# A change to a kernel

A Trainium2 kernel in raw Bass. Each change is traced through the code before it is run; then its result is given, and at the end why.

## The kernel

This version passes the check below. Parts that the changes do not touch are left out, as marked.

~~~python
from contextlib import ExitStack, contextmanager
import math
import concourse.bass as bass
import numpy as np
from concourse import mybir
F32 = mybir.dt.float32
BF16 = mybir.dt.bfloat16
I32 = mybir.dt.int32
ALU = mybir.AluOpType
ACT = mybir.ActivationFunctionType
AX = mybir.AxisListType
P = 128
# ... lines 13 to 17 left out
GB = 4
GT = GB * P
GRP = TOK // GT
# ... lines 21 to 38 left out
        self.engine, self.sem, self.count = engine, sem, 0
# ... lines 40 to 43 left out
class Memory:
    def __init__(self, nc, ctx):
        self.nc, self.ctx = nc, ctx
    def sb(self, name, shape, dt=F32):
        return self.ctx.enter_context(self.nc.sbuf_tensor(name, shape, dt))
    def psum(self, name, shape, dt=F32):
        return self.ctx.enter_context(self.nc.psum_tensor(name, shape, dt))
# ... lines 51 to 69 left out
                def normalize(g):
                    act.wait_ge(n.bias_ready, g + 1)
                    for j in range(BY_ACT):
                        ins = act.activation(n.out(g)[:, j, :], st.x[:, g * GB + j, :], ACT.Identity, bias=n.bias[:, g, j:j + 1],
                                             scale=n.rstd[:, g, j:j + 1])
                    ins.then_inc(n.norm_ready, 1)
# ... lines 76 to 91 left out
                def normalize(g):
                    dve.wait_ge(n.bias_ready, g + 1)
                    for j in range(BY_ACT, GB):
                        ins = dve.tensor_scalar(n.out(g)[:, j, :], st.x[:, g * GB + j, :], n.rstd[:, g, j:j + 1], n.bias[:, g, j:j + 1],
                                                ALU.mult, ALU.add)
                    ins.then_inc(scaled, 1)
# ... lines 98 to 174 left out
        self.ident = mem.sb("ident", [P, P])
# ... lines 176 to 196 left out
def load_table(act, c, func):
    act.activation(c.warm[:, :], c.ones[:, 0:1], func)
# ... lines 199 to 204 left out
        mem = Memory(nc, ctx)
        self.columns = columns
        self.c, self.src, self.dst, self.dst_ch, self.gain, self.shift = c, src, dst, dst_ch, gain, shift
        self.combined, self.router, self.ready, self.banks = combined, router, ready, banks
# ... lines 209 to 212 left out
        self.bias = mem.sb(name + "_bias", [P, GRP, GB])
        self.norm = mem.sb(name + "_norm", [P, 3, GB, D]) if dst is None else None
        self.pt = [mem.psum(f"{name}_pt{n}", [P, GB, P]) for n in range(banks)] if dst_ch is not None and not borrowed else None
# ... lines 216 to 231 left out
    def statistics(self, dve, link, g):
        if self.combined:
            dve.wait_ge(self.gate_ready, g + 1)
            link(combine_group(dve, self.combined, self.gate[:, g % 3, :, :], self.rows(g), link))
        for j in range(GB):
            ins = dve.bn_stats(self.stats[:, g, j, :], self.src[:, g * GB + j, :])
        link(ins)
        for j in range(GB):
            ins = dve.bn_aggr(self.mv[:, g, j, :], self.stats[:, g, j, :])
        ins.then_inc(self.stats_ready, 1)
    def root(self, pool, link, g):
        pool.wait_ge(self.stats_ready, g + 1)
        r = self.rstd[:, g, :]
        link(pool.tensor_scalar(r, self.mv[:, g, :, 1], LN_EPS, None, ALU.add))
        pool.tensor_tensor(r, r, self.c.minus_half[:, :], ALU.pow).then_inc(self.rstd_ready, 1)
# ... lines 247 to 250 left out
    def normalize(self, act, g):
        act.wait_ge(self.bias_ready, g + 1)
        if self.dst is None and g >= 3:
            act.wait_ge(self.turned, g - 2)
        for j in range(GB):
            ins = act.activation(self.out(g)[:, j, :], self.src[:, g * GB + j, :], ACT.Identity, bias=self.bias[:, g, j:j + 1],
                                 scale=self.rstd[:, g, j:j + 1])
        ins.then_inc(self.norm_ready, 1)
# ... lines 259 to 291 left out
def layer_norm(nc, c, name, src, dst, dst_ch=None, gain=None, shift=None, combined=None, fetch=(), fetched=None, router=None,
               ready=(), spent=(), landed=None, blank=(), columns=None):
    AHEAD = 2
# ... lines 295 to 361 left out
def norm_and_norm(nc, c, st, second, columns, cent, score, fetch, fetched, ready, ffn, ffn_fetched, landed):
    E = cent.shape[1]
    with ExitStack() as ctx:
        mem = Memory(nc, ctx)
# ... lines 366 to 369 left out
        bias = mem.sb("n2_bias", [P, GRP, GB])
# ... lines 371 to 373 left out
        pt = [mem.psum(f"n2_pt{n}", [P, GB, P]) for n in range(2)]
        spare = mem.psum("n2_spare", [P, P])
        logits = mem.psum("n2_logits", [P, BLK, E])
# ... lines 377 to 379 left out
        with phase(nc, names, spent=landed) as (block, _, sems):
# ... lines 381 to 391 left out
            def _(dve):
                link = Chain(dve, dve_step)
                def statistics(g):
                    dve.wait_ge(gate_ready, g + 1)
                    link(combine_group(dve, st, gate[:, g % 3, :, :], rows(g), link))
                    for j in range(GB):
                        ins = dve.bn_stats(stats[:, g, j, :], st.x[:, g * GB + j, :])
                    link(ins)
                    for j in range(GB):
                        ins = dve.bn_aggr(mv[:, g, j, :], stats[:, g, j, :])
                    ins.then_inc(stats_ready, 1)
# ... lines 403 to 473 left out
            def _(act):
# ... lines 475 to 479 left out
                def normalize(g):
                    act.wait_ge(bias_ready, g + 1)
                    for j in range(GB):
                        ins = act.activation(st.xn[:, g * GB + j, :], st.x[:, g * GB + j, :], ACT.Identity, bias=bias[:, g, j:j + 1],
                                             scale=first[:, g, j:j + 1])
                    ins.then_inc(norm_ready, 1)
# ... lines 486 to 501 left out
def experts(nc, c, st, name, src_ch, w_tok, n_exp, chunks, func, w1, w2, b1=None, w3=None, b2=None, residual=None, ready=(), spent=(),
# ... lines 503 to 508 left out
    with ExitStack() as ctx:
        mem = Memory(nc, ctx)
        act_out = mem.sb(name + "_act", [P, 2, GT]) if gated else None
        hidden = mem.sb(name + "_hidden", [P, 2, chunks, GT])
# ... lines 513 to 516 left out
        py = [mem.psum(f"{name}_py{k}", [P, GB, D]) for k in range(2)]
# ... lines 518 to 521 left out
        if choice:
            logits, gate_b = choice
# ... lines 524 to 535 left out
        with phase(nc, [name + "_" + n for n in names], GRP // G, spent=list(spent) + (first.sems + second.sems if closing else [])) as (block, i, sems):
# ... lines 537 to 547 left out
            def _(pe):
# ... lines 549 to 574 left out
                def bias(g):
# ... lines 576 to 752 left out
HEADS = 4
HD = 32
# ... lines 755 to 772 left out
def project(nc, c, st, m, w3, taps, w_gates, fetch, fetched, sent):
# ... lines 774 to 780 left out
    with ExitStack() as ctx:
        mem = Memory(nc, ctx)
# ... lines 783 to 792 left out
        pt = mem.psum("gp_ptri", [P, HEADS, SG, P])
# ... lines 794 to 796 left out
        with nc.allow_non_contiguous_dma(reason="128 biases, one to a partition"), phase(nc, names) as (block, _, sems):
# ... lines 798 to 884 left out
            def _(dve):
                link = Chain(dve, dve_step)
                def add_lag(t, n, lag):
# ... lines 888 to 891 left out
                    late = lag if t == 0 else 0
                    to = chunk(n, t)[:, :, late:]
# ... lines 894 to 934 left out
            def _(sp):
                for to, what in fetch:
                    sp.dma_start(to, what).then_inc(fetched, 16)
# ... lines 938 to 954 left out
        E = self.E = experts
# ... lines 956 to 963 left out
        self.weight = mem.sb(name + "_weight", [P, 2, BLK])
# ... lines 965 to 980 left out
        E, wide, S = self.E, BLK * self.E, len(self.size)
# ... lines 982 to 988 left out
        self.logits = early.rearrange("p (b e) -> p b e", e=E)
# ... lines 990 to 1023 left out
def recur(nc, c, st, m, w_o, norm_w, inv, eps, fetch, fetched, r, gate_b, sent_sems):
    with ExitStack() as ctx:
        mem = Memory(nc, ctx)
# ... lines 1027 to 1039 left out
        py = mem.psum("gr_py", [P, SG, P])
# ... lines 1041 to 1048 left out
        E = r.E
        with nc.allow_non_contiguous_dma(reason="biases beside an expert's weights"), phase(nc, names) as (block, _, sems):
# ... lines 1051 to 1060 left out
            def _(sp):
                for t in range(CH):
                    if t == 2:
                        for to, what in fetch:
                            sp.dma_start(to, what).then_inc(fetched, 16)
# ... lines 1066 to 1183 left out
            def _(act):
                def save_tokens(t):
# ... lines 1186 to 1189 left out
                    act.activation(v_tok[:, t % 2, :, :], py[:, :, :], ACT.Copy).then_inc(tok_saved, 1)
# ... lines 1191 to 1193 left out
                def squares(t):
                    act.wait_ge(mixed, t + 1)
                    act.activation(square[:, :, :], o[:, t % 2, :, :], ACT.Square, scale=HD ** -0.5).then_inc(squared, 1)
                def root(t):
                    act.wait_ge(power_sum, t + 1)
                    act.activation(power[:, t % 2, :], power[:, t % 2, :], ACT.Sqrt, bias=eps[:, 0:1]).then_inc(root_ready, 1)
                def save_back(t):
                    act.wait_ge(back_ready, t + 1)
                    act.activation(by_seq[:, :, t, :], py[:, :, :].rearrange("p g (j i) -> p (g j) i", i=CHUNK), ACT.Copy,
                                   scale=norm_w[:, 0:1]).then_inc(back_saved, 1)
# ... lines 1204 to 1224 left out
            def _(dve):
# ... lines 1226 to 1251 left out
                def scale(t):
# ... lines 1253 to 1399 left out
        with phase(nc, names) as (block, _, (out_ready, out_saved_act, out_saved_dve)):
            banks = [px, py, pu, po] + ps
            @block.tensor
            def _(pe):
                for n in range(8):
                    for i in range(4):
                        b = 4 * n + i
                        ins = pe.matmul(banks[n][:, i, :], m.q_ch[:, b * P:(b + 1) * P], w_o[:, :], start=True, stop=True)
                    ins.then_inc(out_ready, 1)
            @block.scalar
            def _(act):
                for n in range(0, 8, 2):
                    act.wait_ge(out_ready, n + 1)
                    act.activation(st.s[:, 4 * n:4 * n + 4, :], banks[n][:, :, :], ACT.Copy).then_inc(out_saved_act, 1)
            @block.vector
            def _(dve):
                for n in range(1, 8, 2):
                    dve.wait_ge(out_ready, n + 1)
                    dve.tensor_copy(st.s[:, 4 * n:4 * n + 4, :], banks[n][:, :, :]).then_inc(out_saved_dve, 1)
class HeadState:
# ... lines 1420 to 1434 left out
    def pairs(self, a):
# ... lines 1436 to 1438 left out
        for s in range(4):
            mine = slice(row * s, row * s + row)
            found += [(self.wo[mine, :], a["L0_ffn_Wo"].rearrange("g d s c -> s (g d) c")[s])]
            for to, name in ((self.bq, "bq"), (self.bk, "bk"), (self.bv, "bv")):
                found.append((to[mine, 0:1], a["L0_ffn_" + name].rearrange("g d s -> (g d) s")[:, s:s + 1]))
        return found
def layers01(nc, c, st, a, landed, band, gathered, scattered, sent_sems, returned):
    E, F = 8, 256
    U = E * F // P
    with ExitStack() as ctx:
        mem = Memory(nc, ctx)
        r = TopTwo(mem, *(nc.dram_tensor("l0x_" + n, (TopTwo.ROWS, D), F32, kind="Internal").ap() for n in ("sent", "made")))
# ... lines 1451 to 1453 left out
        heads_fetched, ffn_fetched, x_fetched, gates_fetched = (
            ctx.enter_context(nc.semaphore("l0_" + n)) for n in ("heads_fetched", "ffn_fetched", "x_fetched", "gates_fetched"))
        with ExitStack() as inner:
# ... lines 1457 to 1481 left out
            layer_norm(nc, c, "l0n1", st.g, st.xn, st.xnt, router=(gw, r.logits, "p b e -> p b e"),
                       ready=((gates_fetched, 16 * len(gates)),), columns=columns)
            ffn = [(r.all[:, :, n * F:(n + 1) * F], a["L0_ffn_" + w].rearrange("p (e f) x -> p e (f x)", f=F // P)) for n, w in enumerate(("W1", "W2"))]
            ffn += [(r.all[:, :, 2 * F + f], a["L0_ffn_b1"].rearrange("p (e f) -> p f e", f=F // P)[:, f, :]) for f in range(F // P)]
            ffn.append((r.all[:, :, 2 * F + F // P:], a["L0_ffn_b2"].unsqueeze(0).to_broadcast([P, E, D])))
# ... lines 1487 to 1490 left out
        mem = Memory(nc, ctx)
# ... lines 1492 to 1507 left out
        with ExitStack() as inner:
            mem = Memory(nc, inner)
            norm1 = Norm(nc, inner, c, "norm1", st.x, st.xn, st.xnt, combined=st, router=(next_gw, score, "p b e -> p e b"),
                         ready=(next_ready,), banks=1, borrowed=True)
            sent_experts(nc, c, st, mem, r, columns, (a["L0_ffn_ln2_g"], a["L0_ffn_ln2_b"]), (ffn_fetched, 16 * len(ffn)), sent_sems,
                         a["x"], x_fetched, next_fetch,
                         next_fetched, (w_b[:, :, :], w_c[:, :, :, :]), norm1, returned, spent=[ffn_fetched, x_fetched, gates_fetched])
        mem = Memory(nc, ctx)
# ... lines 1516 to 1519 left out
        made = nc.dram_tensor("l1x_made", (TOK, D), F32, kind="Internal").ap()
        layer1(nc, c, st, (w_in, taps, conv_b, w_b, w_c, w_out), next_ready, (w1, w3, w2), ffn, next_ffn_fetched, score, sent, made, band,
               gathered, scattered, landed, [next_fetched, next_ffn_fetched])
def sent_experts(nc, c, st, mem, r, columns, closing, ready, sent_sems, x_in, x_fetched, fetch, fetched, blank, norm1, returned, spent):
    PAIRS = r.tiles // 2
    RING = 4
# ... lines 1526 to 1532 stand in the diff
    xt = mem.sb("l0x_xt", [P, 3, 2 * P])
    w = mem.sb("l0x_w", [P, RING, 2, r.SIZE])
    bias = w[:, :, :, 2 * F * P:]
    hidden = mem.sb("l0x_hidden", [P, 2, 2, F, P])
    y = mem.sb("l0x_y", [P, RING, 2, D])
    part_sum = mem.sb("l0x_part_sum", [P, 2, GB, P])
    stats = mem.sb("l0x_stats", [P, GRP, GB, 6])
# ... lines 1540 to 1547 stand in the diff
        loaded = [ctx.enter_context(nc.semaphore(f"l0x_loaded{n}")) for n in range(RING)]
        stored = [ctx.enter_context(nc.semaphore(f"l0x_stored{n}")) for n in range(RING)]
        with phase(nc, ["l0x_" + n for n in names], spent=spent + loaded + stored + norm1.sems) as (block, _, sems):
            (turned, xt_saved, w_copied, up_ready, relu_act, relu_dve, y_ready, y_saved, blanked, summed, acc_ready, stats_ready,
             rstd_ready, centre_ready, normed, n_turned, gate_made, gate_taken, dve_step, pool_step) = sems
            def tiles_of(dram, i):
# ... lines 1554 to 1559 stand in the diff
                return j == 0 or i % 4 != 1
            def act_relus(pairs):
                return sum(F for i in range(pairs) for j in range(2) if by_act(i, j))
            def dve_relus(pairs):
                return 2 * F * pairs - act_relus(pairs)
            @block.sync
            def _(sp):
# ... lines 1567 to 1573 left out
                def store(i):
                    sp.wait_ge(y_saved, i + 1)
# ... lines 1576 to 1578 left out
                for i in range(PAIRS + 3):
                    if i + RING < PAIRS:
                        load(i + RING)
                    if 12 <= i < 12 + GRP:
                        part = group(i - 12)
                        sp.dma_start(st.x[:, part, :], x_in[:, part, :]).then_inc(x_fetched, 16)
                    if i == 12 + GRP:
                        for n in range(2):
                            sp.dma_start(norms[:, n:n + 1], closing[n][0:1, :].rearrange("o d -> d o")).then_inc(x_fetched, 16)
                        sp.wait_ge(blanked, len(blank))
                    if 0 <= i - 13 - GRP < len(fetch):
                        to, what = fetch[i - 13 - GRP]
                        sp.dma_start(to, what).then_inc(fetched, 16)
                    if i >= 3:
                        store(i - 3)
            @block.tensor
            def _(pe):
                def turn(i):
                    pe.wait_ge(loaded[i % RING], 16 * (i // RING + 1))
# ... lines 1598 to 1604 stand in the diff
                    pe.wait_ge(w_copied, i + 1)
                    if i >= 2:
                        pe.wait_ge(relu_act, act_relus(i - 1))
# ... lines 1608 to 1614 stand in the diff
                    pe.wait_ge(relu_act, act_relus(i + 1))
                    pe.wait_ge(relu_dve, dve_relus(i + 1))
                    if i >= 2:
# ... lines 1618 to 1647 stand in the diff
                for i in range(PAIRS + 1):
                    if i < PAIRS:
                        up(i)
                    if i + 2 < PAIRS:
# ... lines 1652 to 1674 stand in the diff
                        act.wait_ge(y_ready, i - 1)
                    for j in range(2):
# ... lines 1677 to 1683 stand in the diff
                    for j in range(GB):
                        ins = act.activation(st.g[:, g * GB + j, :], st.g[:, g * GB + j, :], ACT.Identity, bias=centre[:, g, 0, j:j + 1],
                                             scale=rstd[:, g, 0, j:j + 1])
                    ins.then_inc(normed, 1)
                def normalize_next(g):
                    act.wait_ge(centre_ready, g + 3)
                    for j in range(GB):
# ... lines 1691 to 1711 stand in the diff
                        normalize_next(x - 1)
                    if x + 1 < GRP:
                        make_gate(x + 1)
                    if x >= 1:
                        norm1.save_ch(act, x - 1)
            @block.vector
            def _(dve):
# ... lines 1719 to 1721 left out
                AHEAD = 8
                regs = [[dve.alloc_register(f"l0x_e{k}_{n}") for n in range(AHEAD)] for k in range(2)]
                mine = {}
                def read_experts(first):
                    some = regs[first // AHEAD % 2][:min(AHEAD, r.tiles - first)]
                    dve.load(some, numbers[0:1, first:first + len(some)])
                    for n, reg in enumerate(some):
                        mine[first + n] = dve.snap(reg, min_val=0, max_val=r.E - 1)
                def copy_weights(i):
                    if i >= RING:
                        dve.wait_ge(y_saved, i - RING + 1)
# ... lines 1733 to 1735 left out
                            read_experts(t)
                        ins = dve.tensor_copy(w[:, i % RING, j, :], r.all[:, bass.ds(mine[t], 1), :].rearrange("p o x -> p (o x)"))
                    ins.then_inc(w_copied, 1)
                def relu(i):
                    for j in range(2):
# ... lines 1741 to 1759 stand in the diff
                    for j in range(GB):
                        b = g * GB + j
                        ins = dve.scalar_tensor_tensor(st.g[:, b, :], st.xn[:, b, :], r.weight[:, 1, b:b + 1], part_sum[:, g % 2, j, :],
                                                       ALU.mult, ALU.add)
                    ins.then_inc(summed, 1)
                def statistics(g):
                    dve.wait_ge(summed, 2 * g + 2)
                    for j in range(GB):
                        ins = dve.bn_stats(stats[:, g, j, :], st.g[:, g * GB + j, :])
                    link(ins)
                    for j in range(GB):
                        ins = dve.bn_aggr(moments[:, g, 0, j, :], stats[:, g, j, :])
                    if g >= 2:
                        link(ins)
                    else:
                        ins.then_inc(stats_ready, 1)
                def centring(x):
                    dve.wait_ge(rstd_ready, x + 3)
                    part = sides(x)
                    dve.scalar_tensor_tensor(centre[:, x + 2, part, :], moments[:, x + 2, part, :, 0], -1.0, rstd[:, x + 2, part, :],
                                             ALU.mult, ALU.mult).then_inc(centre_ready, 1)
# ... lines 1781 to 1787 stand in the diff
                        ins = dve.bn_stats(norm1.stats[:, g, j, :], st.x[:, g * GB + j, :])
                    link(ins)
                    for j in range(GB):
                        ins = dve.bn_aggr(moments[:, g + 2, 1, j, :], norm1.stats[:, g, j, :])
                    ins.then_inc(stats_ready, 1)
# ... lines 1793 to 1795 left out
                for i in range(PAIRS + 1):
                    if i + 2 < PAIRS:
                        copy_weights(i + 2)
                    if i < PAIRS:
# ... lines 1800 to 1807 stand in the diff
                        centring(x - 1)
                    if x + 2 < GRP:
                        statistics(x + 2)
                    if 0 <= x < GRP:
                        add_mixer(x)
                norm1.save_logits(dve)
            @block.gpsimd
            def _(pool):
# ... lines 1816 to 1822 left out
                def bring(b):
                    for k, to in enumerate((st.g, st.xn)):
                        pool.indirect_dma_start(to[:, b, :], None, r.made[0:r.tiles_of(r.set_of(b)).stop * r.TILE, :], bass.IndirectOffsetOnAxis(r.slot[:, k, b:b + 1], 0))\
                            .then_inc(returned[b // GB], 16)
# ... lines 1827 to 1829 left out
                def root(x):
                    pool.wait_ge(stats_ready, x + 3)
                    part = sides(x)
                    v = rstd[:, x + 2, part, :]
                    link(pool.tensor_scalar(v, moments[:, x + 2, part, :, 1], LN_EPS, None, ALU.add))
                    half = c.minus_half[:, :].unsqueeze(1).to_broadcast([P, part.stop - part.start, GB])
                    pool.tensor_tensor(v, v, half, ALU.pow).then_inc(rstd_ready, 1)
                def rows_back(s):
                    all_stored(stored_by[s])
                    pool.wait_ge(sent_sems[s], 32 * r.size[s])
# ... lines 1840 to 1859 stand in the diff
    SCALE = HD ** -0.5
    ALL = BATCH * QUADS
    PAIRS = 2 * ALL
    LAG = 5
# ... lines 1864 to 1890 left out
    with ExitStack() as ctx:
        mem = Memory(nc, ctx)
# ... lines 1893 to 1911 left out
        with phase(nc, names, spent=[fetched]) as (block, _, sems):
# ... lines 1913 to 1920 left out
            def _(sp):
                for t in range(CH):
                    sp.dma_start(mine(t), lanes(t)).then_inc(tri_loaded, 16)
                for to, what in gates:
                    sp.dma_start(to, what).then_inc(gates_fetched, 16)
# ... lines 1926 to 1953 left out
            def _(pe):
# ... lines 1955 to 1989 left out
                def turns(n):
                    if x_turn[n]:
                        pe.wait_ge(px_free, x_turn[n])
                    if n < ALL:
                        pe.wait_ge(max_ready, 4 * n + 4)
                        for t in range(2):
                            ins = pe.transpose(px[:, 0, t * P:(t + 1) * P], peak[:, n % 4, t, :, :].rearrange("p g c -> p (g c)"),
                                               c.ident[:, :])
# ... lines 1998 to 2038 left out
            def _(act):
                act.wait_ge(fetched, count)
                def mask(n):
# ... lines 2042 to 2047 left out
                    act.activation(qk[:, b % 2, s, :, :], raw[:, b % 2, :, :], ACT.Identity, bias=spot[:, after:after + 1],
                                   scale=own[:, s:s + 1]).then_inc(qk_saved, 1)
                def exp(n):
# ... lines 2051 to 2053 left out
                    for j in range(2):
                        act.activation(prob[:, (n // 2) % 2, 2 * (n % 2) + j, :, :].rearrange("p t s -> p (t s)"),
                                       pst[(2 * n + j) % 3][:, :, :].rearrange("p t s -> p (t s)"), ACT.Exp, scale=SCALE).then_inc(exp_ready, 1)
# ... lines 2057 to 2063 left out
                def save_flip(b):
                    act.wait_ge(pz_ready, z_turn["flip", b] + 1)
                    act.activation(zt[:, :], pz[:, 0, :], ACT.Identity, bias=bv[:, 0:1]).then_inc(pz_free, 1)
# ... lines 2067 to 2081 left out
            def _(dve):
                dve.wait_ge(fetched, count)
                link = Chain(dve, recip_ready)
                def highest(m, j):
# ... lines 2086 to 2089 left out
                    to = peak[:, n % 4, :, 2 * (m % 2) + j, HD * ((n + 1) % 4)]
                    dve.tensor_reduce(to, ps[(2 * m + j) % 3][:, :, :], AX.X, ALU.max, negate=True).then_inc(max_ready, 1)
# ... lines 2092 to 2101 left out
                def normalize(n):
                    b, s = n // QUADS, n % QUADS
                    got = px[:, 1, :].rearrange("p (t g c) -> p t g c", t=2, g=4)
                    link(dve.reciprocal(recip[:, n % 2, :, :], got[:, :, :, HD]))
                    to = zn[:, b % 2, :, :].rearrange("p t (g x) -> p t g x", g=4)[:, :, :, HD * s:HD * s + HD]
                    return dve.tensor_tensor(to, got[:, :, :, 0:HD], recip[:, n % 2, :, :].unsqueeze(3).to_broadcast([P, 2, 4, HD]), ALU.mult)
# ... lines 2108 to 2146 left out
def layer1(nc, c, st, w, ready, w_ffn, fetch, fetched, score, sent, made, band, gathered, scattered, landed, spent):
# ... lines 2148 to 2151 left out
    E, T, ROUNDS, V = 8, 3, 12, 5
    COUNT = TOK // E
    FC = 2
# ... lines 2155 to 2158 left out
    with ExitStack() as ctx:
        mem = Memory(nc, ctx)
# ... lines 2161 to 2200 left out
        weight = mem.sb("l1x_weight", [P, E, GB])
        rows = mem.sb("l1x_rows", [P, 2, GB, D])
        xt = mem.sb("l1x_xt", [P, 2, GT])
        act_out = mem.sb("l1x_act", [P, 2, GT])
        hidden = mem.sb("l1x_hidden", [P, 2, FC, GT])
# ... lines 2206 to 2211 left out
        pt = mem.psum("l1x_pt", [P, GB, P])
        ph1 = mem.psum("l1x_ph1", [P, GT])
        ph3 = mem.psum("l1x_ph3", [P, GT])
        py = mem.psum("l1x_py", [P, GB, D])
# ... lines 2216 to 2222 left out
        with phase(nc, names, spent=spent) as (block, _, sems):
            (set_, taps_ready, x_ready, z_ready, z_saved, xc_ready, b_ready, drive_ready, state_ready,
# ... lines 2225 to 2227 left out
             down_ready, y_saved) = sems
            @block.sync
            def _(sp):
                sp.dma_start(sent.rearrange("(b p) d -> p b d", p=P), st.xn[:, :, :]).then_inc(kept_in_dram, 16)
                sp.dma_start(made.rearrange("(b p) d -> p b d", p=P), c.zero[:, 0:1, 0:D].to_broadcast([P, BLK, D])).then_inc(kept_in_dram, 16)
                for to, what_ in fetch:
                    sp.dma_start(to, what_).then_inc(fetched, 16)
# ... lines 2235 to 2239 left out
                for g in range(GRP):
                    some = made[g * GT:(g + 1) * GT, :].rearrange("(b p) d -> p b d", p=P)
                    sp.dma_start(st.g[:, g * GB:(g + 1) * GB, :], some).then_inc(landed[g], 16)
            @block.gpsimd
            def _(pool):
# ... lines 2245 to 2270 left out
                def scatter(e):
                    pool.wait_ge(y_saved, e + 1)
# ... lines 2273 to 2284 left out
            def _(pe):
# ... lines 2286 to 2329 left out
                def turn_own():
                    pe.wait_ge(own_ready, 1)
                    pe.transpose(p_count[0:E + 1, 0:P], own[:, :], c.ident[:, :]).then_inc(own_turned, 1)
# ... lines 2333 to 2377 left out
                def up(e, f):
# ... lines 2379 to 2383 left out
                    pe.matmul(ph1[:, :], w1[:, u, :], xt[:, e % 2, :], start=True, stop=True).then_inc(h1_ready, 1)
                    if u >= 1:
                        pe.wait_ge(hidden_ready, u)
                    pe.matmul(ph3[:, :], w3[:, u, :], xt[:, e % 2, :], start=True, stop=True).then_inc(h3_ready, 1)
                def down(e):
                    pe.wait_ge(hidden_ready, FC * (e + 1))
                    if e >= 1:
                        pe.wait_ge(y_saved, e)
# ... lines 2392 to 2442 left out
            def _(act):
                act.wait_ge(*ready)
                def save_z(g, n):
# ... lines 2446 to 2448 left out
                    act.activation(zs[:, g % 2, n, :], p_zo[:, :], ACT.Silu).then_inc(z_saved, 1)
                def activate(g, n):
# ... lines 2451 to 2453 left out
                    act.activation(xc[:, g % 2, n, :, :], p_x[:, :, :], ACT.Silu, bias=conv_b[:, n:n + 1]).then_inc(xc_ready, 1)
                def save_drive(g):
# ... lines 2456 to 2458 left out
                    act.activation(drive[:, g % 2, :], p_yb[0:NSEQ * ROWS, 0:SEQ], ACT.Copy, scale=0.1).then_inc(drive_ready, 1)
# ... lines 2460 to 2462 left out
                def save_xt(e):
# ... lines 2464 to 2466 left out
                    act.activation(xt[:, e % 2, :], pt[:, :, :].rearrange("p b t -> p (b t)"), ACT.Copy).then_inc(xt_saved, 1)
# ... lines 2468 to 2685 left out
def layer2_mix_and_choose(nc, c, st, band, w1, w2, v, ready, scores, chosen, slot, second, src_tok, sent, made, n_exp, count, spent, early):
# ... lines 2687 to 2706 left out
    with ExitStack() as ctx:
        mem = Memory(nc, ctx)
# ... lines 2709 to 2721 left out
        pt = mem.psum("l2_pt", [P, 4 * P])
# ... lines 2723 to 2740 left out
        before = mem.sb("l2c_before", [P, BLK + 1])
# ... lines 2742 to 3110 left out
def layers23(nc, c, st, a, out, landed, band, returned, last_sent, last_brought):
    E, F = 8, 512
    U = E * F // P
    sent = nc.dram_tensor("l2x_sent", (TOK, ROW), F32, kind="Internal").ap()
    made = nc.dram_tensor("l2x_made", (TOK, D), F32, kind="Internal").ap()
    with ExitStack() as ctx:
        mem = Memory(nc, ctx)
# ... lines 3118 to 3124 left out
        fetched, ffn_fetched = (ctx.enter_context(nc.semaphore("l2_" + n)) for n in ("fetched", "ffn_fetched"))
# ... lines 3126 to 3145 left out
        NEXT, HEADS, HD = 6, 16, 64
        PAIRS = HEADS // 2
        mem = Memory(nc, ctx)
# ... lines 3149 to 3151 left out
        logits = mem.sb("l3f_logits", [P, BLK, NEXT])
# ... lines 3153 to 3181 left out
def layer3_attention(nc, c, st, w, ready, fetch, fetched, spent, logits, gate_b, r, sent_sems):
    HEADS, HD = 16, 64
# ... lines 3184 to 3207 left out
        mem = Memory(nc, ctx)
# ... lines 3209 to 3217 left out
        E = r.E
        z = st.g[:, :, :].rearrange("p (n m s) d -> p n m (s d)", n=2, m=PAIRS)
        ps = [mem.psum(f"l3_ps{n}", [P, 2, 512]) for n in range(2)]
        pt = mem.psum("l3_pt", [P, 2, 512])
# ... lines 3222 to 3558 left out
        mem = Memory(nc, ctx)
        later = mem.sb("l2x_rows", [P, (E - EARLY_ROWS) * GB, ROW])
        xt = mem.sb("l2x_xt", [P, 2, GT])
        hidden = mem.sb("l2x_hidden", [P, 2, chunks, GT])
        y = mem.sb("l2x_y", [P, 2, GB, D])
        inner = ctx.enter_context(ExitStack())
        pt = [inner.enter_context(nc.psum_tensor(f"l2x_pt{n}", [P, GB, P], F32)) for n in range(2)]
        ph = [inner.enter_context(nc.psum_tensor(f"l2x_ph{n}", [P, GT], F32)) for n in range(2)]
        py = [inner.enter_context(nc.psum_tensor(f"l2x_py{n}", [P, GB, D], F32)) for n in range(2)]
# ... lines 3568 to 3657 left out
def last_experts(nc, c, st, r, units, ready, spent, sent_sems, returned, out):
    PAIRS = r.tiles // 2
    RING = 4
# ... lines 3661 to 3664 left out
    with ExitStack() as ctx:
        mem = Memory(nc, ctx)
        rows = mem.sb("l3x_rows", [P, RING, 2, D])
        xt = mem.sb("l3x_xt", [P, 3, 2 * P])
        w = mem.sb("l3x_w", [P, RING, 2, r.SIZE])
        act_out = mem.sb("l3x_act", [P, 2, GT])
        hidden = mem.sb("l3x_hidden", [P, 2, GT])
        y = mem.sb("l3x_y", [P, RING, 2, D])
        part_sum = mem.sb("l3x_part_sum", [P, 2, GB, D])
        total = mem.sb("l3x_total", [P, 2, GB, D])
        gate = mem.sb("l3x_gate", [P, 2, GB, D])
        banks = lambda name: [mem.psum(f"l3x_{name}{k}", [P, GT]) for k in range(2)]
        pt, p1, p3, py = banks("pt"), banks("p1"), banks("p3"), banks("py")
# ... lines 3678 to 3681 left out
        with phase(nc, ["l3x_" + n for n in names], spent=list(spent) + loaded + stored) as (block, _, sems):
# ... lines 3683 to 3686 left out
            def group(g):
                return slice(g * GB, (g + 1) * GB)
# ... lines 3689 to 3806 left out
            def _(dve):
                AHEAD = 8
# ... lines 3809 to 3871 left out
                def bring(b):
                    for k, to in enumerate((st.g, st.xn)):
                        pool.indirect_dma_start(to[:, b, :], None, r.made[0:r.tiles_of(r.set_of(b)).stop * r.TILE, :],
                                                bass.IndirectOffsetOnAxis(r.slot[:, k, b:b + 1], 0)).then_inc(returned[b // GB], 16)
# ... lines 3876 to 3882 left out
SG = BATCH // CPB
def gated_stack(nc, a, out):
    with ExitStack() as ctx:
        mem = Memory(nc, ctx)
        c, st = Constants(mem), State(mem)
# ... lines 3888 to 3901 left out
def rows(b, n=128):
# ... lines 3903 to 3981 left out
~~~

## The check

Each version is built for the chip and then run in the instruction-level simulator with its race detector on. The run must end, and the outputs must be finite and agree with the reference within bounds. A version can fail by a data race, a semaphore race, a deadlock, NaN or inf, wrong values, a read of memory that it has not written, or a refusal by the build. The simulator fills memory that was never written with NaN and refuses most reads of bytes that still belong to an earlier tile.

## Change 1, to the kernel above

~~~diff
--- before.py
+++ after.py
@@ -1526,7 +1526,6 @@
     F = 2
     stored_by = [(r.first_tile[s] + r.most[s] + 1) // 2 for s in r.sets]
     loads_from = {r.first_tile[s] // 2: s for s in r.sets}
-    banks = lambda name, n: [mem.psum(f"l0x_{name}{k}", [P, GB, P]) for k in range(n)]
     norms = mem.sb("l0x_norms", [P, 2])
     gate_ch = mem.sb("l0x_gate_ch", [P, 2, GT])
     rows = mem.sb("l0x_rows", [P, RING, 2, D])
@@ -1540,8 +1539,13 @@
     moments = mem.sb("l0x_moments", [P, GRP + 2, 2, GB, 2])
     rstd = mem.sb("l0x_rstd", [P, GRP + 2, 2, GB])
     centre = mem.sb("l0x_centre", [P, GRP + 2, 2, GB])
-    ph, py, pt = banks("ph", 4), banks("py", 2), banks("pt", 2)
-    norm1.pt, norm1.logits = pt[0:1], py[0][:, 0:2, :].rearrange("p a (b e) -> p (a b) e", e=r.E)
+    ph = [mem.psum(f"l0x_ph{k}", [P, 2, F, P]) for k in range(2)]
+    py, pt = (mem.psum("l0x_" + name, [P, 2, 2, P]) for name in ("py", "pt"))
+    p_sum, p_normed, p_gate, p_next = (mem.psum("l0x_" + name, [P, GB, P]) for name in ("p_sum", "p_normed", "p_gate", "p_next"))
+    norm1.pt, norm1.logits = [p_next], py[:, 0, :, :].rearrange("p a (b e) -> p (a b) e", e=r.E)
+    FIRST_TURN = {-2: 27, -1: 31, 0: 35}
+    turn_at = {i: x for x, i in FIRST_TURN.items()}
+    WITHIN = len(FIRST_TURN)
     names = ["turned", "xt_saved", "w_copied", "up_ready", "relu_act", "relu_dve", "y_ready", "y_saved", "blanked", "summed",
              "acc_ready", "stats_ready", "rstd_ready", "centre_ready", "normed", "n_turned", "gate_made", "gate_taken", "dve_step", "pool_step"]
     with ExitStack() as ctx:
@@ -1554,6 +1558,8 @@
                 return dram[2 * i * P:2 * (i + 1) * P, :].rearrange("(j p) d -> p j d", p=P)
             def group(g):
                 return slice(g * GB, (g + 1) * GB)
+            def summing(g):
+                return p_sum if g < WITHIN else ph[g % 2].rearrange("p j f x -> p (j f) x")
             def sides(x):
                 return slice(0 if x + 2 < GRP else 1, 2 if x >= 0 else 1)
             def by_act(i, j):
@@ -1598,7 +1604,7 @@
                     if i >= 2:
                         pe.wait_ge(xt_saved, i - 1)
                     for j in range(2):
-                        ins = pe.transpose(pt[i % 2][:, j, :], rows[:, i % RING, j, :], c.ident[:, :])
+                        ins = pe.transpose(pt[:, i % 2, j, :], rows[:, i % RING, j, :], c.ident[:, :])
                     ins.then_inc(turned, 1)
                 def up(i):
                     pe.wait_ge(xt_saved, i + 1)
@@ -1608,7 +1614,7 @@
                         pe.wait_ge(relu_dve, dve_relus(i - 1))
                     for j in range(2):
                         for f in range(F):
-                            ins = pe.matmul(ph[2 * (i % 2) + j][:, f, :], w[:, i % RING, j, f * P:(f + 1) * P], xt[:, i % 3, j * P:(j + 1) * P],
+                            ins = pe.matmul(ph[i % 2][:, j, f, :], w[:, i % RING, j, f * P:(f + 1) * P], xt[:, i % 3, j * P:(j + 1) * P],
                                             start=True, stop=True)
                         ins.then_inc(up_ready, 1)
                 def down(i):
@@ -1618,30 +1624,32 @@
                         pe.wait_ge(y_saved, i - 1)
                     for j in range(2):
                         for f in range(F):
-                            ins = pe.matmul(py[i % 2][:, j, :], hidden[:, i % 2, j, f, :], w[:, i % RING, j, (F + f) * P:(F + f + 1) * P],
+                            ins = pe.matmul(py[:, i % 2, j, :], hidden[:, i % 2, j, f, :], w[:, i % RING, j, (F + f) * P:(F + f + 1) * P],
                                             start=(f == 0), stop=(f == F - 1))
                     ins.then_inc(y_ready, 1)
                 def add_up(g):
-                    if g < 4:
+                    if 1 <= g < WITHIN:
+                        pe.wait_ge(summed, 2 * g - 1)
+                    if WITHIN <= g < WITHIN + 2:
                         pe.wait_ge(relu_act, act_relus(PAIRS))
                         pe.wait_ge(relu_dve, dve_relus(PAIRS))
-                    else:
-                        pe.wait_ge(summed, 2 * (g - 3))
+                    if g >= WITHIN + 2:
+                        pe.wait_ge(summed, 2 * (g - 1) - 1)
                     for j in range(GB):
-                        b, to = g * GB + j, ph[g % 4][:, j, :]
+                        b, to = g * GB + j, summing(g)[:, j, :]
                         ins = pe.transpose(to, st.xnt[:, b * P:(b + 1) * P], c.ident[:, :])
                     ins.then_inc(acc_ready, 1)
                 def turn_normed(g):
                     pe.wait_ge(normed, g + 1)
                     pe.wait_ge(gate_made, g)
                     for j in range(GB):
-                        ins = pe.transpose(py[1][:, j, :], st.g[:, g * GB + j, :], c.ident[:, :])
+                        ins = pe.transpose(p_normed[:, j, :], st.g[:, g * GB + j, :], c.ident[:, :])
                     ins.then_inc(n_turned, 1)
                 def turn_gate(g):
                     pe.wait_ge(gate_made, g + 1)
                     pe.wait_ge(gate_taken, g)
                     for j in range(GB):
-                        ins = pe.transpose(pt[1][:, j, :], gate_ch[:, g % 2, j * P:(j + 1) * P], c.ident[:, :])
+                        ins = pe.transpose(p_gate[:, j, :], gate_ch[:, g % 2, j * P:(j + 1) * P], c.ident[:, :])
                     ins.then_inc(norm1.gate_ready, 1)
                 turn(0)
                 turn(1)
@@ -1652,23 +1660,37 @@
                         turn(i + 2)
                     if i >= 1:
                         down(i - 1)
-                add_up(0)
-                for x in range(-2, GRP + 1):
+                    if i == FIRST_TURN[-2] - 1:
+                        add_up(0)
+                    if i == FIRST_TURN[-2] + 1:
+                        add_up(1)
+                    if i == FIRST_TURN[-1] + 1:
+                        turn_normed(0)
+                        add_up(2)
+                    if i == FIRST_TURN[-1] + 3:
+                        turn_gate(0)
+                    if i == FIRST_TURN[0] + 1:
+                        turn_normed(1)
+                    if i == FIRST_TURN[0] + 3:
+                        turn_gate(1)
+                add_up(3)
+                add_up(4)
+                for x in range(1, GRP + 1):
+                    if 5 <= x + 4 < GRP:
+                        add_up(x + 4)
                     if 0 <= x + 1 < GRP:
                         turn_normed(x + 1)
                     if x >= 1:
                         norm1.turn(pe, x - 1)
                     if 0 <= x + 1 < GRP:
                         turn_gate(x + 1)
-                    if x + 3 < GRP:
-                        add_up(x + 3)
                     if x >= 1:
                         norm1.route(pe, x - 1)
             @block.scalar
             def _(act):
                 def save_xt(i):
                     act.wait_ge(turned, i + 1)
-                    act.activation(xt[:, i % 3, :].rearrange("p (j x) -> p j x", j=2), pt[i % 2][:, 0:2, :], ACT.Identity,
+                    act.activation(xt[:, i % 3, :].rearrange("p (j x) -> p j x", j=2), pt[:, i % 2, :, :], ACT.Identity,
                                    bias=columns[:, 1:2], scale=columns[:, 0:1]).then_inc(xt_saved, 1)
                 def relu(i):
                     if i >= 2:
@@ -1677,7 +1699,7 @@
                         if by_act(i, j):
                             act.wait_ge(up_ready, 2 * i + j + 1)
                             for f in range(F):
-                                act.activation(hidden[:, i % 2, j, f, :], ph[2 * (i % 2) + j][:, f, :], ACT.Relu,
+                                act.activation(hidden[:, i % 2, j, f, :], ph[i % 2][:, j, f, :], ACT.Relu,
                                                bias=bias[:, i % RING, j, f:f + 1]).then_inc(relu_act, 1)
                 def normalize(g):
                     act.wait_ge(centre_ready, g + 1)
@@ -1691,21 +1713,28 @@
                         ins = act.activation(st.xn[:, g * GB + j, :], st.x[:, g * GB + j, :], ACT.Identity, bias=centre[:, g + 2, 1, j:j + 1],
                                              scale=rstd[:, g + 2, 1, j:j + 1])
                     ins.then_inc(norm1.norm_ready, 1)
-                load_table(act, c, ACT.Relu)
+                def make_gate(g):
+                    if g == 0:
+                        act.wait_ge(x_fetched, 16 * (GRP + 2))
+                    act.wait_ge(n_turned, g + 1)
+                    act.activation(gate_ch[:, g % 2, :], p_normed[:, :, :].rearrange("p j x -> p (j x)"), ACT.Silu, bias=norms[:, 1:2],
+                                   scale=norms[:, 0:1]).then_inc(gate_made, 1)
+                load_table(act, c, ACT.Silu)
                 save_xt(0)
                 save_xt(1)
                 for i in range(PAIRS):
                     relu(i)
                     if i + 2 < PAIRS:
                         save_xt(i + 2)
-                load_table(act, c, ACT.Silu)
-                def make_gate(g):
-                    if g == 0:
-                        act.wait_ge(x_fetched, 16 * (GRP + 2))
-                    act.wait_ge(n_turned, g + 1)
-                    act.activation(gate_ch[:, g % 2, :], py[1][:, :, :].rearrange("p j x -> p (j x)"), ACT.Silu, bias=norms[:, 1:2],
-                                   scale=norms[:, 0:1]).then_inc(gate_made, 1)
-                for x in range(-1, GRP + 1):
+                    if i == FIRST_TURN[-1]:
+                        normalize(0)
+                    if i == FIRST_TURN[-1] + 2:
+                        make_gate(0)
+                    if i == FIRST_TURN[0]:
+                        normalize(1)
+                    if i == FIRST_TURN[0] + 2:
+                        make_gate(1)
+                for x in range(1, GRP + 1):
                     if x + 1 < GRP:
                         normalize(x + 1)
                     if x >= 1:
@@ -1741,19 +1770,19 @@
                         if not by_act(i, j):
                             dve.wait_ge(up_ready, 2 * i + j + 1)
                             for f in range(F):
-                                dve.tensor_scalar(hidden[:, i % 2, j, f, :], ph[2 * (i % 2) + j][:, f, :], bias[:, i % RING, j, f:f + 1], 0.0,
+                                dve.tensor_scalar(hidden[:, i % 2, j, f, :], ph[i % 2][:, j, f, :], bias[:, i % RING, j, f:f + 1], 0.0,
                                                   ALU.add, ALU.max).then_inc(relu_dve, 1)
                 def save_y(i):
                     if i >= RING:
                         dve.wait_ge(stored[i % RING], 16 * (i // RING))
                     dve.wait_ge(y_ready, i + 1)
-                    dve.tensor_tensor(y[:, i % RING, :, :], py[i % 2][:, 0:2, :], bias[:, i % RING, :, F:], ALU.add).then_inc(y_saved, 1)
+                    dve.tensor_tensor(y[:, i % RING, :, :], py[:, i % 2, :, :], bias[:, i % RING, :, F:], ALU.add).then_inc(y_saved, 1)
                 def add_rows(g):
                     dve.wait_ge(acc_ready, g + 1)
                     dve.wait_ge(returned[g], 32 * GB)
                     for j in range(GB):
                         b = g * GB + j
-                        ins = dve.scalar_tensor_tensor(part_sum[:, g % 2, j, :], st.g[:, b, :], r.weight[:, 0, b:b + 1], ph[g % 4][:, j, :],
+                        ins = dve.scalar_tensor_tensor(part_sum[:, g % 2, j, :], st.g[:, b, :], r.weight[:, 0, b:b + 1], summing(g)[:, j, :],
                                                        ALU.mult, ALU.add)
                     ins.then_inc(summed, 1)
                     dve.wait_ge(summed, 2 * g + 1)
@@ -1781,7 +1810,7 @@
                 def add_mixer(g):
                     dve.wait_ge(norm1.gate_ready, g + 1)
                     product = norm1.gate[:, g % 3, :, :]
-                    dve.tensor_tensor(product, pt[1][:, :, :], st.s[:, group(g), :], ALU.mult).then_inc(gate_taken, 1)
+                    dve.tensor_tensor(product, p_gate[:, :, :], st.s[:, group(g), :], ALU.mult).then_inc(gate_taken, 1)
                     dve.wait_ge(gate_taken, g + 1)
                     link(dve.tensor_tensor(st.x[:, group(g), :], st.x[:, group(g), :], product, ALU.add))
                     for j in range(GB):
@@ -1800,8 +1829,16 @@
                         relu(i)
                     if i >= 1:
                         save_y(i - 1)
-                dve.wait_ge(x_fetched, 16 * (GRP + 2))
-                for x in range(-2, GRP + 1):
+                    if i in turn_at:
+                        x = turn_at[i]
+                        if x >= -1:
+                            centring(x - 1)
+                        add_rows(x + 2)
+                        statistics(x + 2)
+                        if x >= 0:
+                            dve.wait_ge(x_fetched, 16 * (GRP + 2))
+                            add_mixer(x)
+                for x in range(1, GRP + 1):
                     if x + 2 < GRP:
                         add_rows(x + 2)
                     if x >= -1:
@@ -1840,20 +1877,24 @@
                     return list(range(BLK)[r.blocks(s)])
                 for b in rows_back(0):
                     bring(b)
+                root(-2)
+                root(-1)
                 late = rows_back(1)
-                for b in late[:-6]:
+                for b in late[:4]:
                     bring(b)
-                late = late[-6:]
-                root(-2)
-                for b in late[:2]:
+                root(0)
+                for b in late[4:8]:
                     bring(b)
-                late = late[2:] + rows_back(2)
-                for x in range(-1, GRP):
+                root(1)
+                late = late[8:]
+                for b in late[:3]:
+                    bring(b)
+                late = late[3:] + rows_back(2)
+                for x in range(2, GRP):
                     root(x)
-                    some = 3 if x <= 0 else 2
-                    for b in late[:some]:
+                    for b in late[:3]:
                         bring(b)
-                    del late[:some]
+                    del late[:3]
 def attention16(nc, c, st, m, h, inv, eps, at, fetched, count, gates, gates_fetched):
     HEADS, HD, ROW = 16, 8, 32
     QUADS = HEADS // 4
~~~

### Trace

1. Hunks, in order.
   - The `banks` lambda goes.
   - PSUM is re-cut. `ph` becomes two tensors `[P, 2, F, P]`. `py` and `pt` become one tensor each, `[P, 2, 2, P]`. `p_sum`, `p_normed`, `p_gate` and `p_next` are new, `[P, GB, P]`. `norm1.pt` and `norm1.logits` are rebound, and `FIRST_TURN`, `turn_at`, `WITHIN` are added.
   - `summing(g)` picks `p_sum` for g < 3, else `ph[g % 2]`.
   - PE: `turn`, `up`, `down` index the new tensors. `add_up` has new waits. `turn_normed` and `turn_gate` have own banks. Groups 0 to 2 move into the pair loop.
   - ACT: one `Silu` table load, `make_gate` moved up, `normalize` and `make_gate` for groups 0 and 1 inside the pair loop.
   - DVE: turns -2, -1, 0 run at i = 27, 31, 35.
   - Pool: `root` and `bring` are reordered.

2. PSUM space. `ph[k]` is 2·2·128·4 = 2048 bytes, one bank, so two banks. `py` and `pt` are 2048 bytes each, two banks. The four others are 512 fp32 each, four banks. The total is 8, as before (4 + 2 + 2). The space closes, and each matmul output of 128 columns stays inside one bank.

3. `add_up` waits. `add_rows(g)` increments `summed` once after the bank is read (to 2g+1) and once after the second product (to 2g+2). For g = 1, `summed >= 1` means group 0 has read `p_sum`. For g = 2, `>= 3` means group 1 has. For g = 5, `>= 7` means group 3 has read `ph[1]`. For g = 7, `>= 11` means group 5 has. Groups 3 and 4 wait for all relus, the last readers of `ph`. These counts are right.

4. In-loop chain. DVE at 27 runs `add_rows(0)`, `statistics(0)`, so `stats_ready` = 1. Pool `root(-2)` gives `rstd_ready` = 1. DVE at 31 runs `centring(-2)`, then group 1. ACT at 31 runs `normalize(0)`, PE at 32 `turn_normed(0)`, ACT at 33 `make_gate(0)`, PE at 34 `turn_gate(0)`. DVE at 35 then has `gate_ready` = 1 for `add_mixer(0)`. Each link needs only earlier trips of the other engines. `x_fetched` is issued by SP through trip 20. No cycle appears here, provided rows of the sets are stored in time and PAIRS reaches at least 38; `r.tiles`, `r.most` and the sets are left out.

5. Pool order. `root(2)` waits `stats_ready >= 5`, which `add_mixer(2)` gives after `add_rows(4)`, which waits `returned[4]` for blocks 16 to 19. Blocks brought before `root(2)` are those of set 0 plus 4 + 4 + 3, where set 1 is that long. With a set 0 of 12 and set 1 of 12 that is 23, enough. `root(3)` sees 26 of 24 needed, `root(4)` 29 of 28, `root(5)` 32 of 32. With a set 0 of 8 and a set 1 of 16 only 19 are brought and block 19 is missing, a hang. The sizes are left out, and the old order allows both splits, so this stays open.

6. `ph` in time. `up(i)` issues j = 0, f = 0 and 1, with `ins.then_inc(up_ready, 1)`, then j = 1 into the same tensor. ACT waits `up_ready, 2 * i + j + 1` and reads `ph[i % 2][:, j, f, :]`. At i = 0, `up_ready` = 1 lets ACT read columns 0 to 255 of bank `ph[0]` while PE writes columns 256 to 511 of the same bank. Before, j = 0 and j = 1 lay in `ph[0]` and `ph[1]`, two banks. Is there any wait on PE between the two j? The loop has none.

7. The bytes are disjoint, so does a disjoint column range clear it? The Trainium skill's PSUM page says a TensorE write and a ScalarE or VectorE read in one bank and one 32-partition quadrant collide even at disjoint columns; the hardware does not arbitrate, and the guard must be by bank and quadrant. All 128 partitions are used here, so quadrants do not separate the accesses.

8. `ph` between ACT and DVE. For i = 1, 5, 9, `by_act(i, 1)` is false, so DVE reads `ph[1][:, 1, ...]` while ACT may still read `ph[1][:, 0, ...]`. DVE waits only on `up_ready`. Reads against reads collide by the same page.

9. `pt` in time. `turn(0)`, `turn(1)` are issued back to back; `if i >= 2` guards only later ones. ACT `save_xt(0)` waits `turned >= 1` and reads `pt[:, 0]` while `turn(1)` may write `pt[:, 1]`, one bank. It recurs: `turn(i)` waits `xt_saved, i - 1`, which leaves `save_xt(i - 1)` open. At i = 4, `xt_saved >= 3` covers pairs 0 to 2, and pair 3 may be under way.

10. `py` in time. `down(i)` waits `y_saved, i - 1`, leaving `save_y(i - 1)` open. DVE at trip i does `relu(i)` first and `save_y(i - 1)` after. At i = 10, once relus of pair 10 are in, `down(10)` writes `py[:, 0]` while DVE reads `py[:, 1]`. Nothing orders the two, and they share a bank. The old `py[i % 2]` gave each parity its own bank, so the old waits sufficed.

11. Accumulation bits in `py`. `down` uses start at f = 0 and stop at f = 1 for j = 0 before j = 1 starts. A start clears bits of the bank, not data, and the other regions are finished groups. No wrong sums from that. `norm1.route` writes `py[:, 0]` only after a chain through `add_mixer`, behind the last `save_y` on DVE. That closes.

12. `p_normed` and `p_gate`. `turn_normed(g)` waits `gate_made, g`; the previous reader is done. `turn_gate(g)` waits `gate_taken, g`. Both close. `gate_ch[:, g % 2]` is refilled by `make_gate(g)` after `n_turned >= g + 1`, and PE issued `turn_gate(g - 2)` before `turn_normed(g)`. That closes too. `p_next` belongs to `norm1` alone, under its own waits.

13. Other places. Relu under the Silu table: the skill says relu is in every set. That closes.

14. Weighing. Region-level counts are right throughout. What the re-cut drops is bank separation: `pt` from the first two turns, `ph` from the first pair, `py` from the second on, each an engine pair with no ordering wait. These arise in the first trips, long before the possible hang of step 5, whose set sizes are unseen. The forecast is a PSUM bank conflict, first at `turn(1)` against `save_xt(0)` or inside `up(0)`. The doubt left is whether the check's detector counts accesses to disjoint columns of one bank.

Verdict before the run: it fails with a data race (chance of passing: 42 in 100).

### Result

The version failed with a data race.

~~~text
PsumBankConflict: PSUM bank conflict (core 0): Activation READ(l0x_pt) and the earlier PE WRITE(l0x_pt) both use PSUM bank 3, partitions 0-31, and nothing orders them: the earlier instruction is PE instruction #4128 and engine Activation is only synchronized with PE instructions through #4126.
Prior Instruction I-9571 :  PE Matmult out=[dt.float32@l0x_pt_set+384:[[512, 128], [1, 128]]] in=[dt.float32@ident_set:[[128, 128], [1, 128]], dt.float32@l0x_rows_set+384:[[1024, 128], [1, 128]]] start_tensor_calc=True stop_tensor_calc=True is_transpose=True tile_size=(128, 128) tile_position=(0, 0)  update:S[l0x_turned]++1
Current Instruction I-10604 : ACT Activation wait:S[l0x_turned]>=1 out=[dt.float32@l0x_xt_set:[[768, 128], [1, 256]]] in=[dt.float32@l0x_pt_set:[[512, 128], [1, 256]], dt.float32@l0f_columns_set+1:[[2, 128], [1, 1]], dt.float32@l0f_columns_set:[[2, 128], [1, 1]], 0] func=ActivationFunctionType.Identity  update:S[l0x_xt_saved]++1
~~~

## Trying a fix

Step 9 found it: the message's PE transpose at `l0x_pt_set+384`, the second of `turn(1)`, has no order against `save_xt(0)` waiting `l0x_turned>=1`, in bank 3. Steps 6, 8 and 10 name the same slip in `ph` and `py`; whole-bank waits must cover all three.

~~~diff
--- before.py
+++ after.py
@@ -1602,6 +1602,6 @@
                 def turn(i):
                     pe.wait_ge(loaded[i % RING], 16 * (i // RING + 1))
-                    if i >= 2:
-                        pe.wait_ge(xt_saved, i - 1)
+                    if i >= 1:
+                        pe.wait_ge(xt_saved, i)
                     for j in range(2):
                         ins = pe.transpose(pt[:, i % 2, j, :], rows[:, i % RING, j, :], c.ident[:, :])
@@ -1621,6 +1621,6 @@
                     pe.wait_ge(relu_act, act_relus(i + 1))
                     pe.wait_ge(relu_dve, dve_relus(i + 1))
-                    if i >= 2:
-                        pe.wait_ge(y_saved, i - 1)
+                    if i >= 1:
+                        pe.wait_ge(y_saved, i)
                     for j in range(2):
                         for f in range(F):
@@ -1698,5 +1698,5 @@
                     for j in range(2):
                         if by_act(i, j):
-                            act.wait_ge(up_ready, 2 * i + j + 1)
+                            act.wait_ge(up_ready, 2 * i + 2)
                             for f in range(F):
                                 act.activation(hidden[:, i % 2, j, f, :], ph[i % 2][:, j, f, :], ACT.Relu,
@@ -1769,5 +1769,6 @@
                     for j in range(2):
                         if not by_act(i, j):
-                            dve.wait_ge(up_ready, 2 * i + j + 1)
+                            dve.wait_ge(up_ready, 2 * i + 2)
+                            dve.wait_ge(relu_act, act_relus(i + 1))
                             for f in range(F):
                                 dve.tensor_scalar(hidden[:, i % 2, j, f, :], ph[i % 2][:, j, f, :], bias[:, i % RING, j, f:f + 1], 0.0,
~~~

Each turn and down now follows the previous reader of its bank; relus start after both halves of `up(i)`, and DVE follows ACT within a shared pair. The waits close no cycle: `save_xt(i + 1)` precedes the in-loop norm work, and `save_y(i - 2)` precedes the turn that DVE runs on its trip. The eight banks stay. The risk left is Pool's order against the unseen set sizes, or a second fault in left-out lines. Chance of passing: 72 in 100.

The patched version passed the check.

The run confirms that the waits clear every bank conflict the detector sees and close no cycle; the patched version was not run on a chip. The patch cures the fault and keeps the four new PSUM tensors, `p_sum`, `p_normed`, `p_gate` and `p_next`, and the in-loop turns. It gives up the overlap of PE's second half of `up(i)` with ACT's first relus, of DVE's relus with ACT's in a pair that both share, and of `turn` and `down` with the preceding save. No run tested the `py` or `ph` hunks alone.

## Why change 1 failed

The deciding rule is the Trainium skill's PSUM page, disjoint columns included: two engines need an order within one bank and 32-partition quadrant. Before the change `pt[i % 2]` lay in separate banks, so `xt_saved, i - 1` protected the one being rewritten.

A chip would be exposed too: where the two accesses overlap in time, by that page it neither arbitrates nor stalls, raises `PSUM_COLLISION`, and colliding readers mostly get wrong data. This version was not run on a chip.

The trace in hindsight. Step 9 decided it, with the bank rule of step 7; step 14 even names `turn(1)` against `save_xt(0)`, the reported pair. One sentence of step 4 is false: "Each link needs only earlier trips of the other engines." ACT `normalize(0)` at trip 31 waits `centre_ready >= 1`, which DVE gives with `centring(-2)` in its own trip 31, and `normalize(1)` needs `centring(-1)` of DVE trip 35 in the same way. In those trips DVE waits for nothing that ACT does after that `normalize`, so no cycle follows.

The result settles the doubt in step 14: the detector does object to disjoint columns. The patched version leaves the Pool order, `FIRST_TURN` and the sizes as they were, and its run ended, so the hang of step 5 does not occur with these sets and the PAIRS condition of step 4 holds. The conflicts of steps 6, 8 and 10 rest on the code and the bank rule, since no message shows them. Steps 4 and 5 rested on left-out sizes, and steps 11 and 12 on left-out `norm1` lines.

To carry over. When PSUM tensors that lay in separate banks, by parity as in `pt` and `py` or by half as in `ph`, are merged into one bank, recheck every wait between two engines per bank and 32-partition quadrant, reads against reads included: a wait that leaves an access to the other part open was safe only because that part lay in another bank.
